# Expert weights derived from the sorted rows, GELU low-half work redivided between Pool and Vector, and finer interleaving of the aggregation, shared-FFN and layer-norm phases

A Trainium2 kernel in raw Bass, reviewed for correctness before it was run.

## The reference

~~~python
import numpy as np
import jax
import jax.numpy as jnp
def _softmax(x, axis=-1):
    return jax.nn.softmax(x, axis=axis)
def _gelu(x):
    return jax.nn.gelu(x, approximate=True)
def _silu(x):
    return jax.nn.silu(x)
def _sigmoid(x):
    return jax.nn.sigmoid(x)
def _layernorm(x, axis=-1, eps=1e-05):
    m = jnp.mean(x, axis=axis, keepdims=True)
    v = jnp.var(x, axis=axis, keepdims=True)
    return (x - m) / jnp.sqrt(v + eps)
def _scatter_add(tgt, idx, src, axis=0):
    return tgt.at[idx].add(src)
def _segment_sum(src, seg, n):
    return jax.ops.segment_sum(src, seg, n)
kernel_name = 'mk_adj_ffn_d1_adj_r2_495cfe'
def setup_inputs(seed: int=0):
    np.random.seed(seed)
    _w = jnp.asarray
    def _rec_inputs():
        import jax
        import jax.numpy as jnp
        _gk = jax.random.key(seed)
        x = 4.136e-05 + 0.9999 * jax.random.normal(jax.random.fold_in(_gk, 1), (2048, 256), jnp.float32)
        _a = jax.random.bernoulli(jax.random.fold_in(_gk, 2), 0.00195312, (2048, 2048))
        _a = jnp.logical_or(_a, jnp.swapaxes(_a, -1, -2))
        _af = _a.astype(jnp.float32)
        adj = _af
        return (x, adj)
    x, adj = _rec_inputs()
    def _L0_gnn_setup():
        import jax, jax.numpy as jnp
        import numpy as np
        N = 8192
        D_IN = 256
        D_OUT = 256
        AVG_DEG = 32.0
        key = jax.random.key(seed)
        k1, k2, k3, k4 = jax.random.split(key, 4)
        p = AVG_DEG / N
        adjacency = (jax.random.uniform(k1, (N, N)) < p).astype(jnp.float32)
        adjacency = jnp.maximum(adjacency, adjacency.T)
        node_degree = jnp.sum(adjacency, axis=1, keepdims=True) + 1.0
        x = jax.random.normal(k2, (N, D_IN), dtype=jnp.float32)
        W = jax.random.normal(k3, (D_IN, D_OUT), dtype=jnp.float32) * (1.0 / np.sqrt(D_IN))
        b = jax.random.normal(k4, (D_OUT,), dtype=jnp.float32) * 0.01
        return {'x': x, 'adjacency': adjacency, 'node_degree': node_degree, 'W': W, 'b': b}
    _L0_gnn_all = _L0_gnn_setup()
    _L0_gnn_in = {k: v for k, v in _L0_gnn_all.items() if k in ('W', 'b')}
    del _L0_gnn_all
    def _L0_ffn_setup():
        import jax, jax.numpy as jnp
        import numpy as np
        E = 8
        K = 1
        D = 256
        I = 1024
        B, T = (2, 1024)
        key = jax.random.key(seed)
        ks = jax.random.split(key, 7)
        s = 0.02
        x = jax.random.normal(ks[0], (B, T, D), jnp.float32)
        gate_w = jax.random.normal(ks[1], (E, D), jnp.float32) * s
        w1 = jax.random.normal(ks[2], (E, I, D), jnp.float32) * s
        w2 = jax.random.normal(ks[3], (E, D, I), jnp.float32) * s
        w3 = jax.random.normal(ks[4], (E, I, D), jnp.float32) * s
        sw1 = jax.random.normal(ks[5], (I, D), jnp.float32) * s
        sw2 = jax.random.normal(ks[6], (D, I), jnp.float32) * s
        return {'x': x, 'gate_w': gate_w, 'w1': w1, 'w2': w2, 'w3': w3, 'sw1': sw1, 'sw2': sw2}
    _L0_ffn_all = _L0_ffn_setup()
    _L0_ffn_in = {k: v for k, v in _L0_ffn_all.items() if k in ('gate_w', 'w1', 'w2', 'w3', 'sw1', 'sw2')}
    del _L0_ffn_all
    return {'x': x, 'adj': adj, 'L0_gnn_W': _L0_gnn_in['W'], 'L0_gnn_b': _L0_gnn_in['b'], 'L0_ffn_gate_w': _L0_ffn_in['gate_w'], 'L0_ffn_w1': _L0_ffn_in['w1'], 'L0_ffn_w2': _L0_ffn_in['w2'], 'L0_ffn_w3': _L0_ffn_in['w3'], 'L0_ffn_sw1': _L0_ffn_in['sw1'], 'L0_ffn_sw2': _L0_ffn_in['sw2']}
def reference(x, adj, L0_gnn_W, L0_gnn_b, L0_ffn_gate_w, L0_ffn_w1, L0_ffn_w2, L0_ffn_w3, L0_ffn_sw1, L0_ffn_sw2):
    import jax
    import jax.numpy as jnp
    def _L0_gnn_ref(x, adjacency, node_degree, W, b):
        import jax, jax.numpy as jnp
        import numpy as np
        N = 8192
        D_IN = 256
        D_OUT = 256
        AVG_DEG = 32.0
        n = adjacency.shape[0]
        a_hat = adjacency + jnp.eye(n, dtype=adjacency.dtype)
        dinv = jax.lax.rsqrt(node_degree)
        a_norm = dinv * a_hat * dinv
        pooled = a_norm @ x + x
        return jax.nn.relu(pooled @ W + b)
    def _L0_ffn_ref(x, gate_w, w1, w2, w3, sw1, sw2):
        import jax, jax.numpy as jnp
        import numpy as np
        E = 8
        K = 1
        D = 256
        I = 1024
        B, T = (2, 1024)
        xf = x.reshape(-1, D)
        logits = xf @ gate_w.T
        wts, idx = jax.lax.top_k(logits, K)
        wts = jax.nn.softmax(wts, axis=-1)
        comb = jnp.einsum('nke,nk->ne', jax.nn.one_hot(idx, E, dtype=xf.dtype), wts)
        h = jax.nn.silu(jnp.einsum('nd,eid->nei', xf, w1)) * jnp.einsum('nd,eid->nei', xf, w3)
        y = jnp.einsum('nei,edi->nd', h * comb[:, :, None], w2)
        y = y + jax.nn.gelu(xf @ sw1.T, approximate=False) @ sw2.T
        return y.reshape(x.shape)
    deg = jnp.maximum((adj != 0).astype(jnp.float32).sum(-1), 1.0)
    x = x + _L0_gnn_ref(_layernorm(x, axis=-1), adj, deg[..., None], L0_gnn_W, L0_gnn_b)
    x = x + _L0_ffn_ref(_layernorm(x, axis=-1)[None], L0_ffn_gate_w, L0_ffn_w1, L0_ffn_w2, L0_ffn_w3, L0_ffn_sw1, L0_ffn_sw2)[0]
    return x
_drawn_inputs = setup_inputs
def setup_inputs(seed=0):
    import zlib
    import numpy as np
    out = dict(_drawn_inputs(seed))
    spreads = {}
    factors = {'L0_gnn_b': 8.0}
    for name, (base, spread) in spreads.items():
        noise = np.random.default_rng([zlib.crc32(name.encode()), seed]).standard_normal(out[name].shape)
        drawn = base * np.exp(spread * noise) if base else spread * noise
        out[name] = jnp.asarray(drawn.astype(out[name].dtype))
    for name, factor in factors.items():
        out[name] = (out[name] * factor).astype(out[name].dtype)
    return out
~~~

## The kernel before

This version passed the check below.

Parts that the change does not touch are left out, as marked.

~~~python
from contextlib import ExitStack
import concourse.bass as bass
from concourse import mybir
F32 = mybir.dt.float32
F32R = mybir.dt.float32r
BF16 = mybir.dt.bfloat16
I32 = mybir.dt.int32
U32 = mybir.dt.uint32
ALU = mybir.AluOpType
ACT = mybir.ActivationFunctionType
AX_X = mybir.AxisListType.X
P = 128
BANK = 512
EPS = 1e-5
def gnn_moe(nc, x_in, adj_t, w_in, b_in, gate_t, experts, sw1_t, sw2_t, out):
    N, D = x_in.shape
    E = gate_t.shape[1]
    I = sw1_t.shape[1]
    NT = N // P
    KD = D // P
    NI = I // P
    QT = BANK // P
    NQ = NT // QT
    CJ = 2
    NC = NT // CJ
    RAW = 4
    TURN = NT - 4
    AR = 4
    HALF = 2 * P
    NB = 2 * NQ * NI
    STEPS = NT + E - 1
    WCOL = experts.shape[2]
    W2AT = 2 * KD * I
    EC = 12
    ECW = WCOL // EC
    ER = 4
    EP = [0, W2AT // 4, W2AT, WCOL]
    EUP = W2AT // ECW
    IH = I // BANK
    assert KD == 2 and IH == 2 and NT == NQ * QT and RAW % 2 == 0 and NC % RAW == 0
    ROW = D + 2
    sorted_x = nc.dram_tensor("sorted_x", (STEPS * P, ROW), F32, kind="Internal").ap()
# ... lines 43 to 97 left out
    r_e = place("r_e", [P, E, NT], F32)
    r_s = place("r_s", [P, STEPS, E], F32)
    pos_f = place("pos_f", [P, NT], F32)
    pos = place("pos", [P, NT], U32)
    step_f = place("step_f", [P, STEPS], F32)
    step_chunks = place("step_chunks", [P, STEPS], I32)
    step_i = place("step_i", [P, STEPS], I32)
    step_slot = place("step_slot", [P, STEPS], I32)
    end_i = place("end_i", [P, E], I32)
    wt_d = place("wt_d", [P, NT], F32)
    wt_e = place("wt_e", [P, NT], F32)
    wt_r = place("wt_r", [P, NT], F32)
    meta = place("meta", [P, STEPS, 2], F32)
    row_token = place("row_token", [P, STEPS], U32)
    sw_at = [top[0]]
    sw1_hi = place("sw1_hi", [P, KD, I], F32R)
    sw1_lo = place("sw1_lo", [P, KD, I], F32R)
    sw2_r = place("sw2_r", [P, NI, 2, D], F32R)
    sil = place("sil", [P, I], F32, sw_at)
    hid = place("hid", [P, I], F32, sw_at)
    hidT_hi = place("hidT_hi", [P, NI, P], F32R, sw_at)
    hidT_lo = place("hidT_lo", [P, NI, P], F32R, sw_at)
    assert sw_at[0] <= top[0]
    zero_at = [top[0]]
    eraw = place("eraw", [P, ER, ECW], F32)
    zeros = place("zeros", [P, ROW], F32, zero_at)
    front = [top[0]]
    ering = place("ering", [P, 2, 2, WCOL], F32R)
    zz = place("zz", [P, NT, 2, D], F32R, front)
    araw = place("araw", [P, RAW, CJ, BANK], F32, front)
    a_hi = place("a_hi", [P, AR, BANK], F32R, front)
    a_lo = place("a_lo", [P, AR, BANK], F32R, front)
    sw1_raw = place("sw1_raw", [P, KD, I], F32, front)
    sw2_raw = place("sw2_raw", [P, NI, D], F32, front)
    w_raw = place("w_raw", [P, KD, D], F32, front)
    w_hi = place("w_hi", [P, KD, D], F32R, front)
# ... lines 134 to 136 left out
    xnT_hi = place("xnT_hi", [P, 2, KD, P], F32R, front)
    xnT_lo = place("xnT_lo", [P, 2, KD, P], F32R, front)
    agg = place("agg", [P, QT, D], F32, agg_at)
    count = place("count", [P, 2, CJ, BANK], BF16, front)
    assert front[0] <= top[0], (front[0], top[0])
    LAST = (NQ - 2) * 2 * NI
    STD_AT, XF_AT, GATE_AT, RANKS_AT, EXP_AT = 6, 10, 12, 15, 18
    with ExitStack() as ctx:
        bank = [ctx.enter_context(nc.psum_tensor(f"bank{i}", [P, BANK], F32)) for i in range(8)]
        def xf_bank(q, b):
            return bank[(0 if q == NQ - 1 else 4) + b]
        def logit_bank(q, b):
            return bank[(0 if q == NQ - 1 else 6) + b]
        def shared_bank(hq, k):
            return bank[(2 if hq > 2 * (NQ - 2) and hq % 2 else 6) + k]
        def sem(name):
            return ctx.enter_context(nc.semaphore(name))
# ... lines 154 to 193 left out
        sh_gelu = sem("sh_gelu")
        sh_hi = sem("sh_hi")
        sh_lo = sem("sh_lo")
        sh_used = sem("sh_used")
        sh_free = sem("sh_free")
        hot_ok = sem("hot_ok")
        rank_ps = sem("rank_ps")
        routed = sem("routed")
        top1_ok = sem("top1_ok")
        exp_ok = sem("exp_ok")
        wt_ok = sem("wt_ok")
        scattered = sem("scattered")
        ehi_loaded = [sem(f"ehi_loaded{h}") for h in range(3)]
        eraw_loaded = [sem(f"eraw_loaded{s}") for s in range(ER)]
        elo_ok = sem("elo_ok")
        xs_loaded = [sem(f"xs_loaded{s}") for s in range(2)]
        xsT_ps = sem("xsT_ps")
# ... lines 211 to 257 left out
        def _(pool):
            selfs = [0]
            def then_wait(ins):
                selfs[0] += 1
                ins.then_inc(pool_self, 1)
                pool.wait_ge(pool_self, selfs[0])
            then_wait(pool.memset(ident[:], 0.0))
            pool.affine_select(out=ident[:], in_=ident[:], compare_op=ALU.not_equal, fill=1.0, base=0,
                               pattern=[[-1, P]], channel_multiplier=1).then_inc(consts, 1)
            pool.memset(zeros[:, 0:D], 0.0).then_inc(consts, 1)
            pool.memset(zeros[:, D:ROW], float(2 * NT * P)).then_inc(consts, 1)
            pool.iota(rows[:, :, D:D + 1], pattern=[[P, NT], [0, 1]], base=0, channel_multiplier=1,
                      allow_small_or_imprecise_dtypes=True).then_inc(consts, 1)
            then_wait(pool.memset(ones[:], 1.0))
            pool.affine_select(out=before[:], in_=ones[:], compare_op=ALU.is_gt, fill=0.0, base=0,
                               pattern=[[1, P]], channel_multiplier=-1).then_inc(consts, 1)
            then_wait(pool.memset(upto[:], 1.0))
            pool.affine_select(out=upto[:], in_=upto[:], compare_op=ALU.is_ge, fill=0.0, base=0,
                               pattern=[[1, E], [-1, E]], channel_multiplier=0).then_inc(consts, 1)
            pool.iota(e_less[:], pattern=[[0, NT], [1, E]], base=-E, channel_multiplier=0,
                      allow_small_or_imprecise_dtypes=True).then_inc(consts, 1)
            pool.iota(k128[:], pattern=[[0, E], [P, NT]], base=0, channel_multiplier=0,
                      allow_small_or_imprecise_dtypes=True).then_inc(consts, 1)
            pool.iota(s_iota[:], pattern=[[1, STEPS], [0, E]], base=0, channel_multiplier=0,
                      allow_small_or_imprecise_dtypes=True).then_inc(consts, 1)
            def adj_lows(q, first, last):
                for j in range(first, last):
                    adj_low(j % (RAW * CJ), q * NT + j)
            def adj_low(u, n):
                pool.wait_ge(adj_hi_ok, n + 1)
                pool.tensor_tensor(a_lo[:, u % AR, :], araw[:, u // CJ, u % CJ, :],
                                   a_hi[:, u % AR, :].bitcast(F32), ALU.subtract).then_inc(adj_lo_ok, 1)
            def first_lows():
                pool.wait_ge(bias_loaded, 16)
                for t in range(NT):
                    adj_low(t % (RAW * CJ), t)
                    pool.wait_ge(z_copied, t + 1)
                    pool.tensor_tensor(norm[:, t, :], norm[:, t, :], bias[:], ALU.add).then_inc(bias_added, 1)
            def shared_lows(first, n):
                with pool.Fori(0, n // 2) as m:
                    for u in range(2):
                        pool.wait_ge(sh_hi, m * 2 + (first + u + 1))
                        pool.tensor_tensor(gel_lo[:, u, :], gel[:, u, :], gel_hi[:, u, :].bitcast(F32),
                                           ALU.subtract).then_inc(sh_lo, 1)
            def expert_high(e, slot, h):
                src = experts[bass.ds(e, 1), :, :].rearrange("a p n -> (a p) n")
                pool.dma_start(ering[:, slot, 0, EP[h]:EP[h + 1]], src[:, EP[h]:EP[h + 1]]
                               ).then_inc(ehi_loaded[h], 16)
            def expert(e, slot, last=None):
                if last is not None:
                    pool.wait_ge(xsT_ps, last)
                expert_high(e, slot, 0)
                expert_high(e, slot, 1)
                for c in range(EC):
                    if c * ECW == EP[2] // 2:
                        if last is not None:
                            pool.wait_ge(steps_done, last)
                        expert_high(e, slot, 2)
                    if c * ECW in EP:
                        pool.wait_ge(ehi_loaded[EP.index(c * ECW)], e * 16 + 16)
                    pool.wait_ge(eraw_loaded[c % ER], (e * (EC // ER) + (c // ER + 1)) * 16)
                    pool.tensor_tensor(ering[:, slot, 1, c * ECW:(c + 1) * ECW], eraw[:, c % ER, :],
                                       ering[:, slot, 0, c * ECW:(c + 1) * ECW].bitcast(F32),
                                       ALU.subtract).then_inc(elo_ok, 1)
            first_lows()
            adj_lows(1, 0, AR)
            for q in range(1, NQ):
                adj_lows(q, AR, NT)
                shared_lows((q - 1) * 2 * NI, NI)
                if q < NQ - 1:
                    adj_lows(q + 1, 0, AR)
                    shared_lows((q - 1) * 2 * NI + NI, NI)
            pool.wait_ge(agg_free, NT)
            for h in range(3):
                expert_high(0, 0, h)
            shared_lows((2 * NQ - 3) * NI, NI)
            pool.wait_ge(pad_zeroed, 16)
            pool.wait_ge(routed, 2)
            pool.wait_ge(wt_ok, 1)
            for t in range(NT):
                pool.indirect_dma_start(out=sorted_x, out_offset=bass.IndirectOffsetOnAxis(ap=pos[:, t:t + 1], axis=0),
                                        in_=rows[:, t, :], in_offset=None).then_inc(scattered, 16)
            pool.wait_ge(elo_ok, EC)
            expert(1, 1)
            with pool.Fori(1, E // 2) as pair:
                for u in range(2):
                    last = pool.value_load(end_i[0:1, bass.ds(pair * 2 + (u - 2), 1)], min_val=1, max_val=STEPS + 1)
                    expert(pair * 2 + u, u, last)
            pool.wait_ge(x2_stored, 16)
            pool.wait_ge(token_ok, 1)
            for s in range(STEPS):
                pool.wait_ge(y_ok, s + 1)
                pool.indirect_dma_start(out=out, out_offset=bass.IndirectOffsetOnAxis(ap=row_token[:, s:s + 1], axis=0),
                                        in_=y_rows[:, s, :], in_offset=None, bounds_check=NT * P - 1,
                                        oob_is_err=False, compute_op=ALU.add).then_inc(out_stored, 16)
            pool.wait_ge(out_stored, 16 * STEPS)
        @block.scalar
        def _(act):
# ... lines 356 to 360 left out
            act.dma_start(sw2_raw[:], sw2_t.rearrange("(k p) n -> p k n", p=P)).then_inc(shared_loaded, 16)
            def stds(k):
                act.wait_ge(var_ready, QT * (k + 1))
                act.activation(std[:], mv[:, :, 1], ACT.Sqrt, bias=eps[:, 0:1]).then_inc(std_ready, 1)
            def xn_high(t):
                act.wait_ge(xnT_ps, t + 1)
# ... lines 367 to 374 left out
            def adj_high(u, loads, used):
                act.wait_ge(adj_loaded[u // CJ], loads * 16)
                if used is not None:
                    act.wait_ge(agg_tile, used)
                act.activation(a_hi[:, u % AR, :], araw[:, u // CJ, u % CJ, :], ACT.Copy).then_inc(adj_hi_ok, 1)
            act.wait_ge(dve_consts, 1)
            stds(0)
            act.wait_ge(consts, 1)
            act.activation(ident_r[:], ident[:], ACT.Copy).then_inc(split_hi, 1)
            act.wait_ge(w_loaded, 16)
            act.activation(w_hi[:], w_raw[:], ACT.Copy).then_inc(split_hi, 1)
            xn_high(0)
            act.wait_ge(consts, 3)
            act.dma_start(sorted_x.rearrange("(s p) d -> p s d", p=P),
                          zeros[:, :].rearrange("p (a d) -> p a d", a=1).to_broadcast([P, STEPS, ROW])
                          ).then_inc(pad_zeroed, 16)
            for t in range(NT):
                if t + 1 < NT:
                    xn_high(t + 1)
                if t % QT == 2 and t // QT + 1 < NQ:
                    stds(t // QT + 1)
                adj_high(t % (RAW * CJ), t // (RAW * CJ) + 1, t - AR + 1 if t >= AR else None)
                z_high(t)
            def adj_highs(q, first, last):
                for j in range(first, last):
                    n = q * NT + j
                    adj_high(n % (RAW * CJ), n // (RAW * CJ) + 1, n - AR + 1)
            def copy_sums(q):
                act.wait_ge(agg_sum, q + 1)
# ... lines 404 to 411 left out
            def shared_blocks(first, n):
                def one(u, m, early):
                    act.wait_ge(sh_ps, m + 1)
                    if not early:
                        act.wait_ge(sh_lo, m - 1)
                    act.activation(gel[:, u, :], bank[4 + u][:, 0:HALF], ACT.Gelu).then_inc(sh_gelu, 1)
                    act.wait_ge(sh_gelu, m + 1)
                    if not early:
                        act.wait_ge(sh_used, m - 1)
                    act.activation(gel_hi[:, u, :], gel[:, u, :], ACT.Copy).then_inc(sh_hi, 1)
                skip = 2 if first == 0 else 0
                for m in range(skip):
                    one(m, m, True)
                with act.Fori(0, (n - skip) // 2) as m:
                    for u in range(2):
                        one(u, m * 2 + (first + skip + u), False)
            def split_shared():
                act.wait_ge(gate_loaded, 16)
                act.wait_ge(dve_consts, 2)
                act.activation(gate_r[:, :, 0:E], gate_raw[:], ACT.Copy).then_inc(split_hi, 1)
                act.wait_ge(shared_loaded, 32)
                act.activation(sw1_hi[:], sw1_raw[:], ACT.Copy).then_inc(split_hi, 1)
                act.activation(sw2_r[:, :, 0, :], sw2_raw[:], ACT.Copy).then_inc(split_hi, 1)
            adj_highs(1, 0, AR)
            copy_sums(0)
            for q in range(1, NQ):
                if q == 1:
                    split_shared()
                adj_highs(q, AR, TURN)
                stds(NQ + q - 1)
                adj_highs(q, TURN, TURN + AR - 1)
                xfT_highs(q - 1)
                adj_highs(q, TURN + AR - 1, NT)
                copy_sums(q)
                if q < NQ - 1:
                    shared_blocks((q - 1) * 2 * NI, NI)
                    adj_highs(q + 1, 0, AR)
                    shared_blocks((q - 1) * 2 * NI + NI, NI)
            shared_blocks(LAST, STD_AT)
            stds(2 * NQ - 1)
            shared_blocks(LAST + STD_AT, XF_AT - STD_AT)
            xfT_highs(NQ - 1)
            shared_blocks(LAST + XF_AT, EXP_AT - XF_AT)
            act.wait_ge(top1_ok, 1)
            act.activation(wt_e[:], wt_d[:], ACT.Exp).then_inc(exp_ok, 1)
            shared_blocks(LAST + EXP_AT, 4 * NI - EXP_AT)
            def load_rows(s, u, dep):
                if dep is not None:
                    act.wait_ge(xsT_ps, dep)
                act.dma_start(xs[:, u, :], sorted_x[bass.ds(s * P, P), 0:D]).then_inc(xs_loaded[u], 16)
            def rows_high(n):
                act.wait_ge(xsT_ps, n)
# ... lines 464 to 473 left out
            def hid_highs(s):
                for h in range(IH):
                    act.wait_ge(hidT_ps, s * IH + (h + 1))
                    act.activation(hidT_hi[:, h * 4:(h + 1) * 4, :],
                                   bank[4 + h][:, :].rearrange("p (k n) -> p k n", n=P), ACT.Copy
                                   ).then_inc(hidT_hi_ok, 1)
            def step(s, u):
                if not isinstance(s, int) or s + 2 < STEPS:
                    load_rows(s + 2, 1 - u, s + 1)
                silus(s)
                if not isinstance(s, int) or s + 1 < STEPS:
                    rows_high(s + 2)
                y_copy(s - 1)
                hid_highs(s)
            act.wait_ge(scattered, 16 * NT)
            load_rows(0, 0, None)
            load_rows(1, 1, None)
            act.dma_start(meta[:], sorted_x.rearrange("(s p) d -> p s d", p=P)[:, :, D:ROW]
                          ).then_inc(meta_loaded, 16)
            rows_high(1)
            load_rows(2, 0, 1)
            silus(0)
            rows_high(2)
            act.wait_ge(sh_free, 2 * 2 * NQ)
            act.dma_start(out.rearrange("(t p) d -> p t d", p=P), resid[:]).then_inc(x2_stored, 16)
            hid_highs(0)
            with act.Fori(0, (STEPS - 3) // 2) as i:
                for u in range(2):
                    step(i * 2 + (1 + u), u)
            for u in range(2):
                step(STEPS - 2 + u, u)
            y_copy(STEPS - 1)
        @block.vector
        def _(dve):
            selfs = [0]
            def chained(ins):
                selfs[0] += 1
                ins.then_inc(dve_self, 1)
            def settle():
                dve.wait_ge(dve_self, selfs[0])
            dve.memset(eps[:], EPS).then_inc(dve_consts, 1)
            dve.memset(gate_r[:].bitcast(F32), 0.0).then_inc(dve_consts, 1)
            chained(dve.memset(scan[:], 0.0))
            def statistics(tiles_of, first, last):
                for i in range(first, last):
                    chained(dve.bn_stats(stats[:, i, :], resid[:, tiles_of[i], :]))
            def aggregates():
                settle()
                for i in range(QT):
                    dve.bn_aggr(mv[:, i, :], stats[:, i, :]).then_inc(var_ready, 1)
            def variances(tiles_of):
                statistics(tiles_of, 0, QT)
                aggregates()
            def normalize(k, tiles_of):
                dve.wait_ge(std_ready, k + 1)
                chained(dve.reciprocal(rstd[:], std[:]))
                settle()
                for i, t in enumerate(tiles_of):
                    dve.tensor_scalar(norm[:, t, :], resid[:, t, :], mv[:, i, 0:1], rstd[:, i:i + 1],
                                      ALU.subtract, ALU.mult).then_inc(ln_ready, 1)
            def group(q):
                return range(q * QT, (q + 1) * QT)
            def xn_low(t):
                dve.wait_ge(xnT_hi_ok, t + 1)
                dve.tensor_tensor(xnT_lo[:, t % 2], bank[4 + t % 2][:, 0:D].rearrange("p (k n) -> p k n", k=KD),
                                  xnT_hi[:, t % 2].bitcast(F32), ALU.subtract).then_inc(xnT_lo_ok, 1)
            def z_low(t):
                dve.wait_ge(z_hi_ok, t + 1)
                dve.wait_ge(z_copied, t + 1)
                dve.tensor_tensor(zz[:, t, 1, :], bank[6 + t % 2][:, 0:D], zz[:, t, 0, :].bitcast(F32),
                                  ALU.subtract).then_inc(z_ok, 1)
            def count_chunk(q, r, loads, n, first):
                dve.wait_ge(adj_loaded[r], loads * 16)
                into = count[:, q % 2, :, :]
# ... lines 548 to 554 left out
            variances(group(0))
            normalize(0, group(0))
            dve.wait_ge(w_loaded, 16)
            dve.wait_ge(split_hi, 2)
            dve.tensor_tensor(w_lo[:], w_raw[:], w_hi[:].bitcast(F32), ALU.subtract).then_inc(split_lo, 1)
            xn_low(0)
            for t in range(NT):
                if t + 1 < NT:
                    xn_low(t + 1)
                g, i = t // QT + 1, t % QT
                if g < NQ and i == 0:
                    dve.wait_ge(x_loaded[g], 16)
                    dve.wait_ge(ln_ready, g * QT)
                if g < NQ and i < 2:
                    statistics(group(g), 2 * i, 2 * i + 2)
                elif g < NQ and i == 2:
                    aggregates()
                z_low(t)
                if g < NQ and i == 2:
                    normalize(g, group(g))
                if t % CJ == CJ - 1:
                    c = t // CJ
                    count_chunk(0, c % RAW, c // RAW + 1, c, c == 0)
            def split_shared():
                dve.wait_ge(split_hi, 3)
                dve.tensor_tensor(gate_r[:, :, E:2 * E], gate_raw[:], gate_r[:, :, 0:E].bitcast(F32),
                                  ALU.subtract).then_inc(split_lo, 1)
                dve.wait_ge(split_hi, 5)
                dve.tensor_tensor(sw1_lo[:], sw1_raw[:], sw1_hi[:].bitcast(F32), ALU.subtract
                                  ).then_inc(split_lo, 1)
                dve.tensor_tensor(sw2_r[:, :, 1, :], sw2_raw[:], sw2_r[:, :, 0, :].bitcast(F32),
                                  ALU.subtract).then_inc(split_lo, 1)
            def count_chunks(q, first, last):
                for c in range(first, last):
                    n = q * NC + c
                    count_chunk(q, c % RAW, n // RAW + 1, n, c == 0)
            def inverse_degree(q):
                dve.wait_ge(deg_ps, q + 1)
                chained(dve.tensor_scalar(deg[:], bank[5][:, 0:QT], 1.0, None, ALU.max))
                settle()
                dve.reciprocal(dinv2[:], deg[:]).then_inc(dinv_ok, 1)
            def finish_gnn(q):
                for it in range(QT):
# ... lines 598 to 611 left out
            def xfT_lows(q):
                for b in range(2):
                    dve.wait_ge(xfT_hi_ok, 2 * q + b + 1)
                    dve.tensor_tensor(two_tiles(xfT_lo, q, b),
                                      xf_bank(q, b)[:, :].rearrange("p (t k n) -> p t k n", t=2, k=KD),
                                      two_tiles(xfT_hi, q, b).bitcast(F32),
                                      ALU.subtract).then_inc(xfT_lo_ok, 1)
            def logits(q):
                def part(b, w):
# ... lines 621 to 628 left out
            def add_shared(hq):
                dve.wait_ge(sh_used, (hq + 1) * NI)
                for k in range(2):
                    chained(dve.tensor_tensor(resid[:, hq * 2 + k, :], shared_bank(hq, k)[:, 0:D],
# ... lines 633 to 655 left out
            dve.wait_ge(ln_ready, NT + (NQ - 1) * QT)
            variances(group(NQ - 1))
            normalize(2 * NQ - 1, group(NQ - 1))
            xfT_lows(NQ - 1)
            add_shared(2 * (NQ - 2))
            logits(NQ - 1)
            dve.wait_ge(logit_ok, 2 * NQ)
            dve.wait_ge(consts, 9)
            def step(ins):
                chained(ins)
                settle()
            def over_e(ap):
                return ap.rearrange("p (t a) -> p t a", a=1).to_broadcast([P, NT, E])
            step(dve.tensor_reduce(top1[:], logit[:], AX_X, ALU.max))
            step(dve.tensor_tensor(hot[:], logit[:], over_e(top1[:]), ALU.is_equal))
            step(dve.tensor_tensor(r_a[:], hot[:], e_less[:], ALU.mult))
            step(dve.tensor_reduce(choice[:], r_a[:], AX_X, ALU.min))
            step(dve.tensor_tensor(hot[:], e_less[:], over_e(choice[:]), ALU.is_equal))
            dve.tensor_copy(hot_b[:], hot[:]).then_inc(hot_ok, 1)
            dve.tensor_tensor(wt_d[:], top1[:], top1[:], ALU.subtract).then_inc(top1_ok, 1)
            dve.wait_ge(rank_ps, 1)
            ZT = NT // 2
            step(dve.tensor_copy(scan[:, 0, ZT:, :], bank[0][:, 0:NT * E].rearrange("p (t e) -> p t e", e=E)))
            step(dve.tensor_tensor(rank[:], bank[1][:, 0:NT * E].rearrange("p (t e) -> p t e", e=E),
                                   scan[:, 0, ZT:, :], ALU.subtract))
            a = 0
            for sh in (1, 2, 4, 8):
                step(dve.tensor_tensor(scan[:, 1 - a, ZT:, :], scan[:, a, ZT:, :],
                                       scan[:, a, ZT - sh:ZT - sh + NT, :], ALU.add))
                a = 1 - a
            total = scan[:, a, ZT + NT - 1, :]
            step(dve.tensor_tensor(r_e[:], total.rearrange("p (e a) -> p e a", a=1).to_broadcast([P, E, NT]),
                                   k128[:], ALU.is_gt))
            step(dve.tensor_reduce(tiles[:], r_e[:], AX_X, ALU.add))
# ... lines 690 to 695 left out
            step(dve.tensor_scalar(ebase[:], ebase[:], float(P), None, ALU.mult))
            step(dve.tensor_tensor(r_a[:], r_a[:],
                                   ebase[:].rearrange("p (a e) -> p a e", a=1).to_broadcast([P, NT, E]), ALU.add))
            step(dve.tensor_tensor(r_a[:], r_a[:], hot[:], ALU.mult))
            step(dve.tensor_reduce(pos_f[:], r_a[:], AX_X, ALU.add))
            dve.tensor_copy(pos[:], pos_f[:]).then_inc(routed, 1)
            step(dve.tensor_tensor(r_s[:], ends[:].rearrange("p (a e) -> p a e", a=1).to_broadcast([P, STEPS, E]),
                                   s_iota[:], ALU.is_le))
            step(dve.tensor_reduce(step_f[:], r_s[:], AX_X, ALU.add))
            step(dve.tensor_scalar(step_i[:], step_f[:], float(E - 1), None, ALU.min))
            step(dve.tensor_scalar(step_slot[:], step_i[:], 1, None, ALU.bitwise_and))
            step(dve.tensor_scalar(step_f[:], step_f[:], float(E - 1), float(EC), ALU.min, ALU.mult))
            step(dve.tensor_scalar(step_chunks[:], step_f[:], float(EUP), None, ALU.add))
            dve.tensor_scalar(end_i[:], ends[:], 1.0, None, ALU.add).then_inc(routed, 1)
            dve.wait_ge(exp_ok, 1)
            step(dve.reciprocal(wt_r[:], wt_e[:]))
            dve.tensor_tensor(rows[:, :, D + 1], wt_e[:], wt_r[:], ALU.mult).then_inc(wt_ok, 1)
            add_shared(2 * NQ - 3)
            for m in range(NB - 2 * NI, NB):
                if m == NB - NI + 2:
                    add_shared(2 * NQ - 2)
                dve.wait_ge(sh_hi, m + 1)
                dve.tensor_tensor(gel_lo[:, m % 2, :], gel[:, m % 2, :], gel_hi[:, m % 2, :].bitcast(F32),
                                  ALU.subtract).then_inc(sh_lo, 1)
                c = m - (NB - 2 * NI)
                if c < EC:
                    if c * ECW in EP:
                        dve.wait_ge(ehi_loaded[EP.index(c * ECW)], 16)
                    dve.wait_ge(eraw_loaded[c % ER], (c // ER + 1) * 16)
                    dve.tensor_tensor(ering[:, 0, 1, c * ECW:(c + 1) * ECW], eraw[:, c % ER, :],
                                      ering[:, 0, 0, c * ECW:(c + 1) * ECW].bitcast(F32),
                                      ALU.subtract).then_inc(elo_ok, 1)
            add_shared(2 * NQ - 1)
            def rows_low(n):
                dve.wait_ge(xsT_hi_ok, n)
                dve.tensor_tensor(xsT_lo[:], bank[7][:, 0:D].rearrange("p (k n) -> p k n", k=KD),
                                  xsT_hi[:].bitcast(F32), ALU.subtract).then_inc(xsT_lo_ok, 1)
            def hids(s):
                for h in range(IH):
                    dve.wait_ge(silu_ok, s * IH + (h + 1))
                    dve.scalar_tensor_tensor(hid[:, h * BANK:(h + 1) * BANK], bank[2 + h][:, :],
                                             meta[:, bass.ds(s, 1), 1:2].rearrange("p a b -> p (a b)"),
                                             sil[:, h * BANK:(h + 1) * BANK], ALU.mult, ALU.mult
                                             ).then_inc(hid_ok, 1)
            def hid_lows(s):
                for h in range(IH):
                    dve.wait_ge(hidT_hi_ok, s * IH + (h + 1))
                    dve.tensor_tensor(hidT_lo[:, h * 4:(h + 1) * 4, :],
                                      bank[4 + h][:, :].rearrange("p (k n) -> p k n", n=P),
                                      hidT_hi[:, h * 4:(h + 1) * 4, :].bitcast(F32), ALU.subtract
                                      ).then_inc(hidT_lo_ok, 1)
            def y_add(s):
                dve.wait_ge(y_copied, s + 1)
                y = y_rows[:, bass.ds(s, 1), :].rearrange("p a d -> p (a d)")
                dve.tensor_tensor(y, bank[6][:, D:2 * D], y, ALU.add).then_inc(y_ok, 1)
            rows_low(1)
            dve.wait_ge(meta_loaded, 16)
            dve.tensor_copy(row_token[:], meta[:, :, 0]).then_inc(token_ok, 1)
            hids(0)
            rows_low(2)
            hid_lows(0)
            def one_step(s, more):
                hids(s)
                if more:
                    rows_low(s + 2)
                y_add(s - 1)
                hid_lows(s)
            with dve.Fori(0, (STEPS - 3) // 2) as i:
                for u in range(2):
                    one_step(i * 2 + (1 + u), True)
            for u in range(2):
                one_step(STEPS - 2 + u, u == 0)
            y_add(STEPS - 1)
        @block.tensor
        def _(pe):
# ... lines 771 to 779 left out
            def z_tile(t):
# ... lines 781 to 790 left out
                ins.then_inc(z_ps, 1)
            def agg_part(j, s, n, first=False):
                pe.wait_ge(adj_lo_ok, n + 1)
                zt = zz[:, bass.ds(j, 1), :, :].rearrange("p a h d -> p (a h d)")
                for it in range(QT):
# ... lines 796 to 799 left out
                    ins = pe.matmul(acc(it)[:, 0:D], a_lo[:, s, it * P:(it + 1) * P], zt[:, 0:D],
                                    start=False, stop=False)
                ins.then_inc(agg_tile, 1)
            def agg_end(q):
                for it in range(QT):
                    ins = pe.matmul(acc(it)[:, :], ident_r[:], zz[:, q * QT + it, :, :].rearrange("p h d -> p (h d)"),
                                    start=False, stop=True)
                ins.then_inc(agg_sum, 1)
                pe.wait_ge(adj_counted, (q + 1) * NT)
                for it in range(QT):
                    for j in range(CJ):
                        ins = pe.matmul(bank[5][:, it:it + 1], count[:, q % 2, j, it * P:(it + 1) * P],
                                        ones[:, 0:1], start=j == 0, stop=j == CJ - 1)
                ins.then_inc(deg_ps, 1)
            pe.wait_ge(consts, 5)
            pe.wait_ge(split_lo, 1)
            xn_transpose(0)
            for t in range(NT):
                if t + 1 < NT:
                    xn_transpose(t + 1)
                z_tile(t)
                if t >= 2:
                    pe.wait_ge(z_ok, t - 1)
                    agg_part(t - 2, (t - 2) % AR, t - 2, t == 2)
            for t in range(NT - 2, NT):
                pe.wait_ge(z_ok, t + 1)
                agg_part(t, t % AR, t)
            pe.wait_ge(z_copied, NT)
            agg_end(0)
# ... lines 829 to 839 left out
            def xf_transposes(q):
                if q == NQ - 1:
                    pe.wait_ge(agg_free, NT)
                elif q > 0:
                    pe.wait_ge(sh_gelu, 2 * q * NI)
                for it in range(QT):
                    t = q * QT + it
# ... lines 847 to 850 left out
            def gate(q):
                if 0 < q < NQ - 1:
                    pe.wait_ge(sh_free, 2 * q * 2)
                for it in range(QT):
                    pe.wait_ge(xfT_lo_ok, 2 * q + (2 if q == NQ - 1 else it // 2 + 1))
                    n = 0
                    for k in range(KD):
# ... lines 858 to 876 left out
            def shared_down(m):
# ... lines 878 to 880 left out
                if ib == 0 and hq:
# ... lines 882 to 885 left out
                    else:
                        pe.wait_ge(sh_free, (hq - 1) * 2)
                pe.wait_ge(sh_lo, m + 1)
                for k in range(2):
                    pe.matmul(shared_bank(hq, k)[:, :], gel_hi[:, m % 2, k * P:(k + 1) * P],
# ... lines 891 to 893 left out
                ins.then_inc(sh_used, 1)
            def shared(first, n, between={}):
                for m in range(first, first + n + 2):
                    if m - first in between:
# ... lines 898 to 945 left out
            def down(s):
# ... lines 947 to 951 left out
                for k in range(NI):
                    if k % (NI // IH) == 0:
                        pe.wait_ge(hidT_lo_ok, s * IH + (k // (NI // IH) + 1))
                    w2 = ering[:, bass.ds(slot, 1), :, W2AT + k * D:W2AT + (k + 1) * D].rearrange("p a h n -> p (a h) n")
                    pe.matmul(bank[6][:, :], hidT_hi[:, k, :], w2, start=k == 0, stop=False)
# ... lines 957 to 983 left out
def kernel(x, adj, L0_gnn_W, L0_gnn_b, L0_ffn_gate_w, L0_ffn_w1, L0_ffn_w2, L0_ffn_w3, L0_ffn_sw1, L0_ffn_sw2):
# ... lines 985 to 1005 left out
    args = [nc.dram_tensor(k, v.shape, mybir.dt.from_np(v.dtype), kind="ExternalInput").ap()
            for k, v in arrays.items()]
    out = nc.dram_tensor("out", np.asarray(x).shape, F32, kind="ExternalOutput").ap()
# ... lines 1009 to 1012 left out
~~~

## The change

The change takes the routing weight off the path to the row scatter. Vector stores `top1 - top1` in the spare column of `rows`, and the exponential and reciprocal are taken later from the `meta` column, giving `row_wt`. Pool takes four more `gel_lo` blocks, so that Vector starts its share at `DVE_AT = 20` and its twelve blocks match the twelve chunks of expert 0. Adjacency tiles of the next group are interleaved with pairs of shared-FFN blocks, and the first phase spreads aggregation and normalization over more trips, so that no engine waits in one long stretch.

~~~diff
--- before.py
+++ after.py
@@ -103,12 +103,12 @@
     step_chunks = place("step_chunks", [P, STEPS], I32)
     step_i = place("step_i", [P, STEPS], I32)
     step_slot = place("step_slot", [P, STEPS], I32)
     end_i = place("end_i", [P, E], I32)
-    wt_d = place("wt_d", [P, NT], F32)
-    wt_e = place("wt_e", [P, NT], F32)
-    wt_r = place("wt_r", [P, NT], F32)
+    wt_e = place("wt_e", [P, STEPS], F32)
+    wt_r = place("wt_r", [P, STEPS], F32)
     meta = place("meta", [P, STEPS, 2], F32)
+    row_wt = place("row_wt", [P, STEPS], F32)
     row_token = place("row_token", [P, STEPS], U32)
     sw_at = [top[0]]
     sw1_hi = place("sw1_hi", [P, KD, I], F32R)
     sw1_lo = place("sw1_lo", [P, KD, I], F32R)
@@ -139,9 +139,10 @@
     agg = place("agg", [P, QT, D], F32, agg_at)
     count = place("count", [P, 2, CJ, BANK], BF16, front)
     assert front[0] <= top[0], (front[0], top[0])
     LAST = (NQ - 2) * 2 * NI
-    STD_AT, XF_AT, GATE_AT, RANKS_AT, EXP_AT = 6, 10, 12, 15, 18
+    STD_AT, XF_AT, GATE_AT, RANKS_AT = 6, 10, 12, 15
+    DVE_AT = 20
     with ExitStack() as ctx:
         bank = [ctx.enter_context(nc.psum_tensor(f"bank{i}", [P, BANK], F32)) for i in range(8)]
         def xf_bank(q, b):
             return bank[(0 if q == NQ - 1 else 4) + b]
@@ -200,9 +201,8 @@
         rank_ps = sem("rank_ps")
         routed = sem("routed")
         top1_ok = sem("top1_ok")
         exp_ok = sem("exp_ok")
-        wt_ok = sem("wt_ok")
         scattered = sem("scattered")
         ehi_loaded = [sem(f"ehi_loaded{h}") for h in range(3)]
         eraw_loaded = [sem(f"eraw_loaded{s}") for s in range(ER)]
         elo_ok = sem("elo_ok")
@@ -263,10 +263,10 @@
                 pool.wait_ge(pool_self, selfs[0])
             then_wait(pool.memset(ident[:], 0.0))
             pool.affine_select(out=ident[:], in_=ident[:], compare_op=ALU.not_equal, fill=1.0, base=0,
                                pattern=[[-1, P]], channel_multiplier=1).then_inc(consts, 1)
-            pool.memset(zeros[:, 0:D], 0.0).then_inc(consts, 1)
-            pool.memset(zeros[:, D:ROW], float(2 * NT * P)).then_inc(consts, 1)
+            then_wait(pool.memset(zeros[:], 0.0))
+            pool.memset(zeros[:, D:D + 1], float(2 * NT * P)).then_inc(consts, 1)
             pool.iota(rows[:, :, D:D + 1], pattern=[[P, NT], [0, 1]], base=0, channel_multiplier=1,
                       allow_small_or_imprecise_dtypes=True).then_inc(consts, 1)
             then_wait(pool.memset(ones[:], 1.0))
             pool.affine_select(out=before[:], in_=ones[:], compare_op=ALU.is_gt, fill=0.0, base=0,
@@ -293,13 +293,19 @@
                     adj_low(t % (RAW * CJ), t)
                     pool.wait_ge(z_copied, t + 1)
                     pool.tensor_tensor(norm[:, t, :], norm[:, t, :], bias[:], ALU.add).then_inc(bias_added, 1)
             def shared_lows(first, n):
-                with pool.Fori(0, n // 2) as m:
+                def one(u, m):
+                    pool.wait_ge(sh_hi, m + 1)
+                    pool.tensor_tensor(gel_lo[:, u, :], gel[:, u, :], gel_hi[:, u, :].bitcast(F32),
+                                       ALU.subtract).then_inc(sh_lo, 1)
+                if n == 2:
                     for u in range(2):
-                        pool.wait_ge(sh_hi, m * 2 + (first + u + 1))
-                        pool.tensor_tensor(gel_lo[:, u, :], gel[:, u, :], gel_hi[:, u, :].bitcast(F32),
-                                           ALU.subtract).then_inc(sh_lo, 1)
+                        one(u, first + u)
+                else:
+                    with pool.Fori(0, n // 2) as m:
+                        for u in range(2):
+                            one(u, m * 2 + (first + u))
             def expert_high(e, slot, h):
                 src = experts[bass.ds(e, 1), :, :].rearrange("a p n -> (a p) n")
                 pool.dma_start(ering[:, slot, 0, EP[h]:EP[h + 1]], src[:, EP[h]:EP[h + 1]]
                                ).then_inc(ehi_loaded[h], 16)
@@ -324,17 +330,18 @@
             for q in range(1, NQ):
                 adj_lows(q, AR, NT)
                 shared_lows((q - 1) * 2 * NI, NI)
                 if q < NQ - 1:
-                    adj_lows(q + 1, 0, AR)
-                    shared_lows((q - 1) * 2 * NI + NI, NI)
+                    for j in range(AR):
+                        adj_lows(q + 1, j, j + 1)
+                        shared_lows((q - 1) * 2 * NI + NI + j * NI // AR, NI // AR)
             pool.wait_ge(agg_free, NT)
             for h in range(3):
                 expert_high(0, 0, h)
-            shared_lows((2 * NQ - 3) * NI, NI)
+            shared_lows(LAST + NI, DVE_AT - NI)
             pool.wait_ge(pad_zeroed, 16)
             pool.wait_ge(routed, 2)
-            pool.wait_ge(wt_ok, 1)
+            pool.wait_ge(top1_ok, 1)
             for t in range(NT):
                 pool.indirect_dma_start(out=sorted_x, out_offset=bass.IndirectOffsetOnAxis(ap=pos[:, t:t + 1], axis=0),
                                         in_=rows[:, t, :], in_offset=None).then_inc(scattered, 16)
             pool.wait_ge(elo_ok, EC)
@@ -383,17 +390,17 @@
             act.activation(ident_r[:], ident[:], ACT.Copy).then_inc(split_hi, 1)
             act.wait_ge(w_loaded, 16)
             act.activation(w_hi[:], w_raw[:], ACT.Copy).then_inc(split_hi, 1)
             xn_high(0)
-            act.wait_ge(consts, 3)
+            act.wait_ge(consts, 2)
             act.dma_start(sorted_x.rearrange("(s p) d -> p s d", p=P),
                           zeros[:, :].rearrange("p (a d) -> p a d", a=1).to_broadcast([P, STEPS, ROW])
                           ).then_inc(pad_zeroed, 16)
             for t in range(NT):
+                if t % QT == 2 and t // QT + 1 < NQ:
+                    stds(t // QT + 1)
                 if t + 1 < NT:
                     xn_high(t + 1)
-                if t % QT == 2 and t // QT + 1 < NQ:
-                    stds(t // QT + 1)
                 adj_high(t % (RAW * CJ), t // (RAW * CJ) + 1, t - AR + 1 if t >= AR else None)
                 z_high(t)
             def adj_highs(q, first, last):
                 for j in range(first, last):
@@ -421,11 +428,15 @@
                     act.activation(gel_hi[:, u, :], gel[:, u, :], ACT.Copy).then_inc(sh_hi, 1)
                 skip = 2 if first == 0 else 0
                 for m in range(skip):
                     one(m, m, True)
-                with act.Fori(0, (n - skip) // 2) as m:
+                if n - skip == 2:
                     for u in range(2):
-                        one(u, m * 2 + (first + skip + u), False)
+                        one(u, first + skip + u, False)
+                else:
+                    with act.Fori(0, (n - skip) // 2) as m:
+                        for u in range(2):
+                            one(u, m * 2 + (first + skip + u), False)
             def split_shared():
                 act.wait_ge(gate_loaded, 16)
                 act.wait_ge(dve_consts, 2)
                 act.activation(gate_r[:, :, 0:E], gate_raw[:], ACT.Copy).then_inc(split_hi, 1)
@@ -444,18 +455,16 @@
                 adj_highs(q, TURN + AR - 1, NT)
                 copy_sums(q)
                 if q < NQ - 1:
                     shared_blocks((q - 1) * 2 * NI, NI)
-                    adj_highs(q + 1, 0, AR)
-                    shared_blocks((q - 1) * 2 * NI + NI, NI)
+                    for j in range(AR):
+                        adj_highs(q + 1, j, j + 1)
+                        shared_blocks((q - 1) * 2 * NI + NI + j * NI // AR, NI // AR)
             shared_blocks(LAST, STD_AT)
             stds(2 * NQ - 1)
             shared_blocks(LAST + STD_AT, XF_AT - STD_AT)
             xfT_highs(NQ - 1)
-            shared_blocks(LAST + XF_AT, EXP_AT - XF_AT)
-            act.wait_ge(top1_ok, 1)
-            act.activation(wt_e[:], wt_d[:], ACT.Exp).then_inc(exp_ok, 1)
-            shared_blocks(LAST + EXP_AT, 4 * NI - EXP_AT)
+            shared_blocks(LAST + XF_AT, 4 * NI - XF_AT)
             def load_rows(s, u, dep):
                 if dep is not None:
                     act.wait_ge(xsT_ps, dep)
                 act.dma_start(xs[:, u, :], sorted_x[bass.ds(s * P, P), 0:D]).then_inc(xs_loaded[u], 16)
@@ -491,8 +500,10 @@
             act.dma_start(meta[:], sorted_x.rearrange("(s p) d -> p s d", p=P)[:, :, D:ROW]
                           ).then_inc(meta_loaded, 16)
             rows_high(1)
             load_rows(2, 0, 1)
+            act.wait_ge(meta_loaded, 16)
+            act.activation(wt_e[:], meta[:, :, 1], ACT.Exp).then_inc(exp_ok, 1)
             silus(0)
             rows_high(2)
             act.wait_ge(sh_free, 2 * 2 * NQ)
             act.dma_start(out.rearrange("(t p) d -> p t d", p=P), resid[:]).then_inc(x2_stored, 16)
@@ -523,13 +534,14 @@
                     dve.bn_aggr(mv[:, i, :], stats[:, i, :]).then_inc(var_ready, 1)
             def variances(tiles_of):
                 statistics(tiles_of, 0, QT)
                 aggregates()
-            def normalize(k, tiles_of):
-                dve.wait_ge(std_ready, k + 1)
-                chained(dve.reciprocal(rstd[:], std[:]))
-                settle()
-                for i, t in enumerate(tiles_of):
+            def normalize(k, tiles_of, first=0, last=QT):
+                if first == 0:
+                    dve.wait_ge(std_ready, k + 1)
+                    chained(dve.reciprocal(rstd[:], std[:]))
+                    settle()
+                for i, t in list(enumerate(tiles_of))[first:last]:
                     dve.tensor_scalar(norm[:, t, :], resid[:, t, :], mv[:, i, 0:1], rstd[:, i:i + 1],
                                       ALU.subtract, ALU.mult).then_inc(ln_ready, 1)
             def group(q):
                 return range(q * QT, (q + 1) * QT)
@@ -566,13 +578,13 @@
                     dve.wait_ge(x_loaded[g], 16)
                     dve.wait_ge(ln_ready, g * QT)
                 if g < NQ and i < 2:
                     statistics(group(g), 2 * i, 2 * i + 2)
-                elif g < NQ and i == 2:
+                elif g < NQ:
+                    normalize(g, group(g), 2 * (i - 2), 2 * (i - 1))
+                z_low(t)
+                if g < NQ and i == 1:
                     aggregates()
-                z_low(t)
-                if g < NQ and i == 2:
-                    normalize(g, group(g))
                 if t % CJ == CJ - 1:
                     c = t // CJ
                     count_chunk(0, c % RAW, c // RAW + 1, c, c == 0)
             def split_shared():
@@ -659,9 +671,9 @@
             xfT_lows(NQ - 1)
             add_shared(2 * (NQ - 2))
             logits(NQ - 1)
             dve.wait_ge(logit_ok, 2 * NQ)
-            dve.wait_ge(consts, 9)
+            dve.wait_ge(consts, 8)
             def step(ins):
                 chained(ins)
                 settle()
             def over_e(ap):
@@ -671,9 +683,9 @@
             step(dve.tensor_tensor(r_a[:], hot[:], e_less[:], ALU.mult))
             step(dve.tensor_reduce(choice[:], r_a[:], AX_X, ALU.min))
             step(dve.tensor_tensor(hot[:], e_less[:], over_e(choice[:]), ALU.is_equal))
             dve.tensor_copy(hot_b[:], hot[:]).then_inc(hot_ok, 1)
-            dve.tensor_tensor(wt_d[:], top1[:], top1[:], ALU.subtract).then_inc(top1_ok, 1)
+            dve.tensor_tensor(rows[:, :, D + 1], top1[:], top1[:], ALU.subtract).then_inc(top1_ok, 1)
             dve.wait_ge(rank_ps, 1)
             ZT = NT // 2
             step(dve.tensor_copy(scan[:, 0, ZT:, :], bank[0][:, 0:NT * E].rearrange("p (t e) -> p t e", e=E)))
             step(dve.tensor_tensor(rank[:], bank[1][:, 0:NT * E].rearrange("p (t e) -> p t e", e=E),
@@ -706,19 +718,16 @@
             step(dve.tensor_scalar(step_slot[:], step_i[:], 1, None, ALU.bitwise_and))
             step(dve.tensor_scalar(step_f[:], step_f[:], float(E - 1), float(EC), ALU.min, ALU.mult))
             step(dve.tensor_scalar(step_chunks[:], step_f[:], float(EUP), None, ALU.add))
             dve.tensor_scalar(end_i[:], ends[:], 1.0, None, ALU.add).then_inc(routed, 1)
-            dve.wait_ge(exp_ok, 1)
-            step(dve.reciprocal(wt_r[:], wt_e[:]))
-            dve.tensor_tensor(rows[:, :, D + 1], wt_e[:], wt_r[:], ALU.mult).then_inc(wt_ok, 1)
             add_shared(2 * NQ - 3)
-            for m in range(NB - 2 * NI, NB):
+            for m in range(LAST + DVE_AT, NB):
                 if m == NB - NI + 2:
                     add_shared(2 * NQ - 2)
                 dve.wait_ge(sh_hi, m + 1)
                 dve.tensor_tensor(gel_lo[:, m % 2, :], gel[:, m % 2, :], gel_hi[:, m % 2, :].bitcast(F32),
                                   ALU.subtract).then_inc(sh_lo, 1)
-                c = m - (NB - 2 * NI)
+                c = m - (LAST + DVE_AT)
                 if c < EC:
                     if c * ECW in EP:
                         dve.wait_ge(ehi_loaded[EP.index(c * ECW)], 16)
                     dve.wait_ge(eraw_loaded[c % ER], (c // ER + 1) * 16)
@@ -733,9 +742,9 @@
             def hids(s):
                 for h in range(IH):
                     dve.wait_ge(silu_ok, s * IH + (h + 1))
                     dve.scalar_tensor_tensor(hid[:, h * BANK:(h + 1) * BANK], bank[2 + h][:, :],
-                                             meta[:, bass.ds(s, 1), 1:2].rearrange("p a b -> p (a b)"),
+                                             row_wt[:, bass.ds(s, 1)],
                                              sil[:, h * BANK:(h + 1) * BANK], ALU.mult, ALU.mult
                                              ).then_inc(hid_ok, 1)
             def hid_lows(s):
                 for h in range(IH):
@@ -750,8 +759,11 @@
                 dve.tensor_tensor(y, bank[6][:, D:2 * D], y, ALU.add).then_inc(y_ok, 1)
             rows_low(1)
             dve.wait_ge(meta_loaded, 16)
             dve.tensor_copy(row_token[:], meta[:, :, 0]).then_inc(token_ok, 1)
+            dve.wait_ge(exp_ok, 1)
+            step(dve.reciprocal(wt_r[:], wt_e[:]))
+            step(dve.tensor_tensor(row_wt[:], wt_e[:], wt_r[:], ALU.mult))
             hids(0)
             rows_low(2)
             hid_lows(0)
             def one_step(s, more):
@@ -810,9 +822,9 @@
                     for j in range(CJ):
                         ins = pe.matmul(bank[5][:, it:it + 1], count[:, q % 2, j, it * P:(it + 1) * P],
                                         ones[:, 0:1], start=j == 0, stop=j == CJ - 1)
                 ins.then_inc(deg_ps, 1)
-            pe.wait_ge(consts, 5)
+            pe.wait_ge(consts, 4)
             pe.wait_ge(split_lo, 1)
             xn_transpose(0)
             for t in range(NT):
                 if t + 1 < NT:
~~~

## The check

The check is the build for the chip, then a run in the instruction-level simulator with its race detector on. The run must end, and the outputs must be finite and agree with the reference within bounds. The ways it can end:

A. it passes
B. a data race: two accesses to the same memory (SBUF, PSUM or DRAM) that nothing orders, a PSUM bank conflict among them
C. a semaphore race: a wait that different increments can meet, or an increment or clear that is not ordered with a wait and can change what the wait sees
D. deadlock or hang: instructions wait on each other for ever, whether the build finds the cycle, the simulator stops, or the run times out
E. NaN or inf turns up in an output or on the way
F. wrong values: finite, but they differ from the reference by more than the check allows
G. a read of memory that was never written or still holds another tile's data, or an access out of bounds
H. the build refuses the kernel: no space, an operand or instruction that the hardware rules do not allow, or a check of the builder such as low-precision accumulation
I. the chip stops the program with an error

## The review, before the run

Sizes: NT=16, NI=8, NQ=4, NB=64, LAST=32, STEPS=23, EC=12, AR=4.

**Handover of `sh_lo` from Pool to Vector (least trust).** Two engines increment `sh_lo`, while PE and ACT wait on its count.
- Before, Pool did blocks 40..47 and Vector 48..63. Between them stood `add_shared(2 * NQ - 3)`, which waits `sh_used >= 48`. That needs PE's down(47), which needs `sh_lo >= 48`, so Pool's last increment came before Vector's first.
- Now Pool does 40..51 (`shared_lows(LAST + NI, DVE_AT - NI)`) and Vector starts at 52. `add_shared(5)` still proves only block 47.
- Vector's block 52 waits `sh_hi >= 53`. ACT reaches that after `act.wait_ge(sh_lo, m - 1)` and `act.wait_ge(sh_used, m - 1)` with m=52, which is 51 in both. This proves Pool's blocks through 50, not 51.
- Pool's block 51 needs only `sh_hi >= 52`. Its increment and Vector's block-52 increment are therefore unordered.
- PE's `pe.wait_ge(sh_lo, m + 1)` for m=51 wants 52, as does ACT's wait for m=53. Either increment can meet them. If Vector's lands first, PE reads `gel_lo[:, 1]` while Pool still owes it.
- The likely timing is benign, because ACT runs a Gelu and a Copy between the two `sh_hi` increments. No line enforces it. The similar handover of `elo_ok` is guarded by `pool.wait_ge(elo_ok, EC)`; this one has lost its guard.
- Slot 0 itself is safe: `sh_used >= 51` proves down(50) has read `gel_lo[:, 0]`.

**Counts around that loop.** Vector does 52..63, so c runs 0..11 and `elo_ok` reaches 12. At m=58, `add_shared(6)` waits `sh_used >= 56`, which needs lows only through 55. No cycle.

**`consts`.** There is one increment fewer: ident 1, zeros 2, token iota 3, `before` 4, `upto` 5, `e_less` 6, `k128` 7, `s_iota` 8. The waits became 2, 4 and 8, which match. The overlapping memsets of `zeros` are ordered by `then_wait`.

**Weights.**
- Vector writes `rows[:, :, D + 1]`, and Pool waits `top1_ok` before scattering.
- Pad rows hold token 4096 and weight input 0, so every element of `meta` is written and finite.
- ACT waits `meta_loaded` and then increments `exp_ok`. Vector waits it and settles both steps before `hids(0)`.
- exp(0) times its reciprocal is 1, as top-1 softmax requires. Pad tokens exceed the bounds check and are skipped.

**First phase.**
- Aggregation at i=1 feeds `stds` at the next trip's start. ACT needs nothing from a later Vector trip there.
- The `normalize` half (0,2) gives tiles 4g and 4g+1 one trip before the first transpose of group g is needed, and the half (2,4) gives tiles 4g+2 and 4g+3.
- `rstd` is settled in the first half. `mv` and `stats` are guarded by `dve.wait_ge(ln_ready, g * QT)` before reuse.

**Interleaving.**
- ACT and Pool use the same order of one adjacency tile and two shared blocks, with block parity kept.
- `adj_high` for tiles 0..3 needs only its chunk's load and the previous group's `agg_tile`.
- The Vector order of `count_chunks` against `add_shared` is not shown. If late chunks precede an `add_shared`, freeing their slots could close a cycle, which leaves a small risk.

**Space.** Three [P,16] buffers became three [P,23], 96 bytes more per partition. The total is not visible.

Chances: A 13%, B 6%, C 69%, D 6%, E 1%, F 2%, G 1%, H 2%, I 0%.
Forecast: C.

## The result

The version failed with a semaphore race.

~~~text
SemaphoreRace: DVE (I-2351) increments semaphore 148:sh_lo from 52 to 53 and is not ordered after PE (I-4212)'s wait for it >= 52, which can be met by Pool (I-715) (incremented it to 52) and also by this update: on hardware the wait may pass after either.
~~~

## The repair

A later version passed the same check. Against the failing version:

~~~diff
--- before.py
+++ after.py
@@ -714,18 +714,19 @@
             step(dve.tensor_tensor(r_s[:], ends[:].rearrange("p (a e) -> p a e", a=1).to_broadcast([P, STEPS, E]),
                                    s_iota[:], ALU.is_le))
             step(dve.tensor_reduce(step_f[:], r_s[:], AX_X, ALU.add))
             step(dve.tensor_scalar(step_i[:], step_f[:], float(E - 1), None, ALU.min))
             step(dve.tensor_scalar(step_slot[:], step_i[:], 1, None, ALU.bitwise_and))
             step(dve.tensor_scalar(step_f[:], step_f[:], float(E - 1), float(EC), ALU.min, ALU.mult))
             step(dve.tensor_scalar(step_chunks[:], step_f[:], float(EUP), None, ALU.add))
             dve.tensor_scalar(end_i[:], ends[:], 1.0, None, ALU.add).then_inc(routed, 1)
             add_shared(2 * NQ - 3)
+            dve.wait_ge(sh_used, LAST + DVE_AT)
             for m in range(LAST + DVE_AT, NB):
                 if m == NB - NI + 2:
                     add_shared(2 * NQ - 2)
                 dve.wait_ge(sh_hi, m + 1)
                 dve.tensor_tensor(gel_lo[:, m % 2, :], gel[:, m % 2, :], gel_hi[:, m % 2, :].bitcast(F32),
                                   ALU.subtract).then_inc(sh_lo, 1)
                 c = m - (LAST + DVE_AT)
                 if c < EC:
                     if c * ECW in EP:
@@ -818,20 +819,20 @@
                                     start=False, stop=True)
                 ins.then_inc(agg_sum, 1)
                 pe.wait_ge(adj_counted, (q + 1) * NT)
                 for it in range(QT):
                     for j in range(CJ):
                         ins = pe.matmul(bank[5][:, it:it + 1], count[:, q % 2, j, it * P:(it + 1) * P],
                                         ones[:, 0:1], start=j == 0, stop=j == CJ - 1)
                 ins.then_inc(deg_ps, 1)
             pe.wait_ge(consts, 4)
+            xn_transpose(0)
             pe.wait_ge(split_lo, 1)
-            xn_transpose(0)
             for t in range(NT):
                 if t + 1 < NT:
                     xn_transpose(t + 1)
                 z_tile(t)
                 if t >= 2:
                     pe.wait_ge(z_ok, t - 1)
                     agg_part(t - 2, (t - 2) % AR, t - 2, t == 2)
             for t in range(NT - 2, NT):
                 pe.wait_ge(z_ok, t + 1)
~~~

## Which parts matter

Each of these was run through the same check:

- only the part of the repair at lines 723 to 723 (from `for m in range(LAST + DVE_AT, NB):`) of the failing version: passed the check
- only the part of the repair at lines 827 to 828 (from `pe.wait_ge(split_lo, 1)`) of the failing version: failed with a semaphore race, as before

## Why

**The two writers of `sh_lo`.** Blocks count from 0, and each block adds one to `sh_lo`. Pool does blocks 0 to 39 in its `q` loop. It then runs `shared_lows(LAST + NI, DVE_AT - NI)`, which with `LAST` = 32, `NI` = 8 and `DVE_AT` = 20 is blocks 40 to 51. Pool's last increment therefore takes the semaphore from 51 to 52. Vector starts at `for m in range(LAST + DVE_AT, NB):`, which is block 52, so its first increment is the one that the tool saw go "from 52 to 53".

**The wait that can be fooled.** PE's `shared_down(m)` executes `pe.wait_ge(sh_lo, m + 1)`. The value 52 belongs to m = 51, whose low half Pool writes into `gel_lo[:, 1, :]`. If Vector's increment landed while Pool's block 51 was unfinished, the count would go from 51 to 52 by Vector's hand. PE would then pass without Pool's data.

**What orders Vector's block 52.**
- `add_shared(2 * NQ - 3)` is `add_shared(5)`. It waits `sh_used` >= 48, which proves Pool's blocks only through 47.
- `dve.wait_ge(sh_hi, m + 1)` waits for 53. ACT reaches that increment after `act.wait_ge(sh_lo, m - 1)` and `act.wait_ge(sh_used, m - 1)`, both 51 for m = 52. They prove blocks through 50.
- Nothing requires block 51.

So Pool's 52nd increment and Vector's first are unordered. In the simulated run Pool came first, but the detector asks for an order, not an outcome.

**Why the earlier version passed.** Pool stopped after block 47 and Vector began at block 48. The `sh_used` >= 48 inside `add_shared(5)` needed PE's block 47, which needed `sh_lo` >= 48. That call guarded the handover. The change moved the handover four blocks later and left the guard at 48.

**The repair.** The line that matters is `dve.wait_ge(sh_used, LAST + DVE_AT)`, a wait for 52. PE raises `sh_used` to 52 at the end of `shared_down(51)`, after its wait for `sh_lo` >= 52. While Vector is still held, only Pool can meet that wait. Vector's increment therefore follows both Pool's increment and PE's wait, which is the order that the tool said was missing. This is a cure: the wrong early release of PE is no longer possible.

It adds no cycle in the code shown. PE's block 51 needs Pool's block 51 and ACT's `sh_hi` of 52, and neither depends on a Vector block from 52 on.

The runs of parts agree. That line alone passed. Moving `xn_transpose(0)` ahead of `pe.wait_ge(split_lo, 1)` alone still failed with a semaphore race; it concerns PE's start and has nothing to do with this fault.

**Not settled.** ACT's wait in block 53 is also for `sh_lo` >= 52 and had the same ambiguity; the tool names only PE's wait. With the added line alone the check passes, so no separate line for ACT was needed. The time that the extra wait costs Vector is not shown.

## On a chip

It could do harm, silently: if Pool's block 51 finished after Vector's block 52, PE could multiply stale or half-written residues from `gel_lo[:, 1, :]` and give finite wrong sums, and ACT could pass its own wait and overwrite `gel[:, 1, :]` while Pool still reads it. The likely timing is in Pool's favour, since ACT runs a Gelu and a Copy between the two `sh_hi` increments, but no line enforces that. This rests on the code and on the Trainium skill's "Trainium Architecture — The Big Picture", which says that engines run in parallel and synchronize only through semaphores; no chip run is shown.

## The review in hindsight

The review was right, in the letter and in the place. The deciding step was to ask what each guard proves about Pool's last block rather than whether a guard exists. It found that `add_shared(5)` proves block 47 and that ACT's waits, "which is 51 in both", prove block 50, so that "Its increment and Vector's block-52 increment are therefore unordered."

It also compared the handover before and after the change. That showed that the old split had been safe because its boundary fell where `add_shared(2 * NQ - 3)` already waited. It named PE's wait for 52 at m = 51, which is the wait in the tool's message. It listed ACT's wait for m = 53 as well, which the tool did not name. No real flaw shows in the part that decided the forecast.

## What to carry to other kernels

When work that feeds one counting semaphore, one per block, passes from one engine to another, and some wait asks for the count that the old engine's last increment is meant to reach, the new engine's first increment must come after the old engine's last one. Find the wait that proves it and compute its value. If a change moves the boundary, recompute that value: here a `sh_used` wait of 48 guarded a handover at block 48 but not one at block 52. A chain through a third engine that is double-buffered tends to prove one block too few, as ACT's `m - 1` waits did here.
